# A change to a kernel

A Trainium2 kernel in raw Bass. Each change is traced through the code before it is run; then its result is given, and at the end why.

## The inputs

From the reference program:

~~~python
kernel_name = 'mk_metaformer_d2_conv_nchw128_r4_c515b0'
~~~

The reference program's inputs, by name, type and shape:

~~~text
x: float32 [4, 32, 28, 28]
L0_conv_w_shift1: float32 [32, 32, 1, 1]
L0_conv_w_add1: float32 [32, 32, 1, 1]
L0_conv_bn1_gamma: float32 [32]
L0_conv_bn1_beta: float32 [32]
L0_conv_bn1_mean: float32 [32]
L0_conv_bn1_var: float32 [32]
L0_conv_w_shift2: float32 [32, 32, 3, 3]
L0_conv_w_add2: float32 [32, 32, 3, 3]
L0_conv_bn2_gamma: float32 [32]
L0_conv_bn2_beta: float32 [32]
L0_conv_bn2_mean: float32 [32]
L0_conv_bn2_var: float32 [32]
L0_ffn_ffn_w1: float32 [33, 19, 32, 128]
L0_ffn_ffn_b1: float32 [33, 19, 128]
L0_ffn_ffn_w2: float32 [33, 19, 128, 32]
L0_ffn_ffn_b2: float32 [33, 19, 32]
L0_ffn_wq: float32 [33, 19, 32, 32]
L0_ffn_wk: float32 [33, 19, 32, 32]
L0_ffn_wv: float32 [33, 19, 32, 32]
L0_ffn_wo: float32 [33, 19, 32, 32]
L0_ffn_attn_mask: bool [33, 19]
L0_ffn_ffn_mask: bool [33, 19]
L1_conv_w1: float32 [32, 32, 3, 3]
L1_conv_b1: float32 [32]
L1_conv_w2: float32 [32, 32, 3, 3]
L1_conv_b2: float32 [32]
L1_conv_s_in: float32 [1]
L1_conv_s_a1: float32 [1]
L1_conv_s_a2: float32 [1]
L1_ffn_sigma: float32 [16]
L1_ffn_phi: float32 [1024, 16]
L1_ffn_M_u: float32 [4, 3, 32, 32]
L1_ffn_M_phi_plus: float32 [4, 16, 32, 32]
L1_ffn_M_phi_minus: float32 [4, 16, 32, 32]
L1_ffn_log_weights: float32 [4]
L1_ffn_gumbel: float32 [4]
~~~

## The kernel

This version passes the check below. Parts that the changes do not touch are left out, as marked.

~~~python
from contextlib import ExitStack
import concourse.bass as bass
from concourse import mybir
F32 = mybir.dt.float32
BF16 = mybir.dt.bfloat16
I32 = mybir.dt.int32
U32 = mybir.dt.uint32
U8 = mybir.dt.uint8
ALU = mybir.AluOpType
ACT = mybir.ActivationFunctionType
AX = mybir.AxisListType
ds = bass.ds
P = 128
NIMG, C, SIDE = 4, 32, 28
T = SIDE * SIDE
QU = T // 4
HT = T // 2
HROWS = SIDE // 2
PS_ = SIDE + 2
PADF = 904
# ... lines 21 to 27 stand in the diff
NPH = T // 2
SCALED = (9, 25, 2)
MIXED_AT = (9, 18)
QC, Q0 = (4 * QT, 3 * QT), (0, 4 * QT)
PR = 4
ADDS = (5, 4)
ADDED = (0, 5, 9)
# ... lines 35 to 40 stand in the diff
_c, CC = 0, {}
for _n, _w in (("bones", 128), ("vsel", 32), ("spread", 512), ("eps5", 1), ("eps6", 1), ("head", 0), ("ident", 128), ("nident", 128), ("sel1", 256), ("sel2", 256), ("corr", 128),
               ("perm", 128), ("zero", 128), ("ones", 128), ("dsel", 128), ("dmask", 1),
               ("iota", 4), ("blk4", NB), ("opw", NOPS)):
# ... lines 45 to 55 left out
def active_steps(e, code, step):
    def taken():
        return e.snap(code, min_val=0, max_val=4 * NB + 7)
    assert 2 + STEPS[0] * STEPS[1] >= NB
# ... lines 60 to 72 left out
def build(nc, x, par, con, ws1, wa1c, wa1r, ws2, wa2c, wa2r, amt, fmt, fwa, fwb, aw,
          cw1, cw2, phe, pho, mpp, mpm, mu, out):
    with ExitStack() as ctx:
        def sb(name, shape, dt=F32):
            return ctx.enter_context(nc.sbuf_tensor(name, shape, dt))
        def sem(name):
            return ctx.enter_context(nc.semaphore(name))
        PS = ctx.enter_context(nc.psum_tensor("PS", [P, 8, 512], F32))
        X = sb("X", [P, T]); XN = sb("XN", [P, T])
        TMP = sb("TMP", [P, NIMG * PS_ * PS_])
        XC, SQ, SD, RS = (TMP[:, n * T:n * T + T] for n in range(4))
        SDC = sb("SDC", [P, QU]); RSC = sb("RSC", [P, QU]); Y1 = sb("Y1", [P, T])
        H1P = sb("H1P", [P, PADF]); S2P = sb("S2P", [P, PADF])
        Y2R = TMP[:, :].rearrange("p (b t) -> p b t", b=NIMG)
        X1 = sb("X1", [P, T]); HSUM = sb("H", [P, PS_ * SIDE]); H = HSUM[:, 0:T]
        pool_ = sb("pool_", [P, 2 * NQ * T + NK * (NPH + 1)])
# ... lines 89 to 91 left out
        HIDT = arena[:, 0:4 * T].rearrange("p (n t) -> p n t", n=8)
        UEV = arena[:, 0:4 * T].rearrange("p (n t) -> p n t", n=8)
        HE = sb("HE", [P, NK, NPH])
        QZ = sb("QZ", [P, 4, T])
        Y1R = QZ
        PAR = sb("PAR", [P, PC["n"]]); CON = sb("CON", [P, CC["n"]])
        WS1 = sb("WS1", [P, P]); DMK = sb("DMK", [P, 1]); CORRN = sb("CORRN", [P, C])
        VSEL2 = sb("VSEL2", [P, 2, C]); SPR2 = sb("SPR2", [P, 512])
        WA1 = sb("WA1", [P, CQ]); WA1R = sb("WA1R", [P, C])
        WS2 = sb("WS2", [P, 9, P]); WA2 = sb("WA2", [P, 9 * CQ]); WA2R = sb("WA2R", [P, 9 * C])
        BN = sb("BN", [P, 24])
        AMT = sb("AMT", [P, NOPS * NB], U8); FMT = sb("FMT", [P, NOPS * NB], U8)
# ... lines 104 to 110 stand in the diff
        W4R = sb("W4R", [P, 4, C])
        VT = sb("VT", [P, NIMG, NQ * C])
        TOPS = sb("TOPS", [P, NQ, NIMG]); REST = sb("REST", [P, NQ, NIMG])
        MB = sb("MB", [P, NQ, P], BF16); MROW = sb("MROW", [P, T], BF16)
        IDB = sb("IDB", [P, QT], BF16); MINUS = sb("MINUS", [P, QT], BF16)
        CEN = sb("CEN", [P, P])
# ... lines 117 to 119 left out
        NUM = RS; DEN = SD
        PT = arena[:, 0:PR * NIMG * QC[0]].rearrange("p (n b t) -> p n b t", n=PR, b=NIMG)
        RISE = arena[:, 0:2 * NIMG * HT].rearrange("p (n b t) -> p n b t", n=2, b=NIMG)
        APART = arena[:, 8 * HT:9 * HT]
        ACC = arena[:, PR * NIMG * QC[0]:(PR + 1) * NIMG * QC[0]].rearrange("p (b t) -> p b t", b=NIMG)
        CW1 = sb("CW1", [P, 9 * P]); CW2 = sb("CW2", [P, 9 * P])
        CQ1 = sb("CQ1", [P, 9 * P], BF16); CQ2 = sb("CQ2", [P, 9 * P], BF16)
# ... lines 127 to 129 left out
        NMG = sb("NMG", [P, 1])
        WMX = sb("WMX", [P, 2]); WRW = sb("WRW", [P, 2]); QS = sb("QS", [P, 24])
        MPP = sb("MPP", [P, 4, P]); MPM = sb("MPM", [P, 4, P]); MSC = sb("MSC", [P, 4, P])
# ... lines 133 to 144 left out
        def con_(name, w=None, rows=P):
            a = CC[name]
            return CON[0:rows, a:a + (w or P)]
        def par_(name, i=0, w=1):
            return PAR[:, PC[name] + i:PC[name] + i + w]
        def half(ap, h):
            return ap[:, h * HT:(h + 1) * HT]
# ... lines 152 to 160 left out
        def bank(b, w=HT, rows_=slice(0, P)):
            return PS[rows_, b, 0:w]
# ... lines 163 to 170 left out
        SEL = {True: con_("sel1", 256).rearrange("p (c m) -> p c m", c=CQ),
               False: con_("sel2", 256).rearrange("p (c m) -> p c m", c=CQ)}
        def by_image(src, n, c0=0, w=None):
            return [(slice(32 * b, 32 * b + 32), bass.AP(src.tensor, c0 + 8 * n * b, [[32 * n, 4], [n, 8], [1, w or n]])) for b in range(NIMG)]
        s = {n: sem(n) for n in (
            "sp_woke idle_src corr_in y2_first act_half wa2r_in first_half vsel_made spread_in ws_rep x_low_in x_in par_in con_in wa1_in w_a_in sum_in mask_in ws2_in cw_in strip_in mst_in "
            "cen_ready sx_cent sx_sq ln_mean ln_cent ln_sq ln_var ln_sd ln_rs ln_bc ln_out con_mean con_head "
# ... lines 178 to 184 stand in the diff
        ).split()}
        ctx.enter_context(nc.allow_non_contiguous_dma("weights' rows are short"))
        block = ctx.enter_context(nc.Block())
        @block.sync
        def _(sp):
            sp.dma_start(half(X, 0), half(x, 0)).then_inc(s["x_in"], 16)
# ... lines 191 to 213 left out
            sp.dma_start(HE[:, :, :], bass.AP(phe.tensor, 0, [[1, P], [LE, NK], [1, NPH]])).then_inc(s["strip_in"], 16)
            sp.dma_start(SPR2[4:P, :], con[0:P - 4, CC["spread"]:CC["spread"] + 512]).then_inc(s["spread_in"], 16)
            sp.wait_ge(s["ring_free"], NG)
# ... lines 217 to 223 stand in the diff
                c = sp.snap(code, min_val=0, max_val=4 * NB + 7)
                op = NOPS - (sp.snap(raw, min_val=0, max_val=(NOPS + 1) * OPW - 1) >> OPW.bit_length() - 1)
                sp.reg_mov(which, (NB - (c >> 2)) * NOPS + op)
                w = sp.snap(which, min_val=0, max_val=NB * NOPS - 1)
# ... lines 228 to 247 stand in the diff
            for b in range(NIMG):
                for lag in range(3):
                    sp.dma_start(ULAG[32 * lag:32 * lag + 32, b, :], UPZ[32 * b:32 * b + 32, 2 - lag:2 - lag + T]).then_inc(s["lags_in"], 16)
# ... lines 251 to 258 left out
        def _(g):
# ... lines 260 to 272 left out
            g.tensor_tensor(CORRN[0:2 * C, :].rearrange("p (a c) -> p a c", a=4),
                            pair[:, :, 0, :], pair[:, :, 1, :], ALU.add).then_inc(s["corr_in"], 1)
# ... lines 275 to 285 left out
            g.memset(B2C[:, :], 0.0).then_inc(s["ffn_h"], 1)
            eye = con_("ident").rearrange("p (n m) -> p n m", n=4)
            g.tensor_tensor(STK[:, :], eye[:, 0, :], eye[:, 1, :], ALU.add).then_inc(s["stacked"], 1)
            for n in (2, 3):
                g.wait_ge(s["stacked"], n - 1)
                g.tensor_tensor(STK[:, :], STK[:, :], eye[:, n, :], ALU.add).then_inc(s["stacked"], 1)
            g.memset(MINUS[:, :], -1.0).then_inc(s["zeroed"], 1)
            g.tensor_copy(IDB[:, :], con_("ident", QT)).then_inc(s["zeroed"], 1)
            g.wait_ge(s["vsel_made"], 1)
            for e in range(2):
                g.tensor_copy(VSEL2[:, e, :].rearrange("p (b j) -> p b j", b=NIMG)[:, :, 4 * e:4 * e + 4],
                              con_("vsel", C).rearrange("p (b j) -> p b j", b=NIMG)[:, :, 4 * e:4 * e + 4]).then_inc(s["vsel_made"], 1)
            g.tensor_tensor(CEN[:, :], con_("ident"), con_("bones"), ALU.subtract).then_inc(s["cen_ready"], 1)
            g.wait_ge(s["ln_out"], 2)
# ... lines 300 to 305 left out
            g.memset(UPZ, 0.0).then_inc(s["zeroed"], 1)
            g.memset(URV, 0.0).then_inc(s["zeroed"], 1)
            g.wait_ge(s["q_xin"], 2)
# ... lines 309 to 317 stand in the diff
                w = EI if k else QU
                a.activation(SDC[:, 0:w], bank(2, w), ACT.Sqrt, bias=con_(eps, 1)).then_inc(s["ln_sd"], 1)
            def norm(k, eps):
                for h in range(2):
                    if k == 0:
                        a.wait_ge(s["ln_cent"], h + 1)
                    else:
                        a.wait_ge(s["ln_mean"], 2 * (k - k // 3) + h + 1)
                    a.activation(half(SQ, h), half(XC, h) if k == 0 else bank(h), ACT.Square).then_inc(s["ln_sq"], 1)
                deviations(k, eps)
            a.dma_start(half(X, 1), half(x, 1)).then_inc(s["x_low_in"], 16)
            a.wait_ge(s["con_head"], 16)
            a.activation(WSM[:, 44:45], con_("eps6", 1), ACT.Sqrt)
            norm(0, "eps6")
            a.wait_ge(s["par_in"], 80)
            a.activation(BN[:, 0:2], par_("va", 0, 2), ACT.Sqrt, bias=con_("eps5", 1)).then_inc(s["bn_sd"], 1)
# ... lines 334 to 338 left out
            a.activation(WSM[:, 44:45], con_("eps6", 1), ACT.Sqrt)
            for h in range(2):
                a.wait_ge(s["c1_done"], h + 1)
                a.activation(Y1R[:, 0:2, h * HT:h * HT + HT], PS[:, 4 - 4 * h:6 - 4 * h, 0:HT], ACT.Copy).then_inc(s["y1_ready"], 1)
# ... lines 343 to 370 left out
            a.activation(inner(3, 1, 1)[64:P, 0, :, :], grid(PS[64:P, 3, 0:HT]), ACT.Copy).then_inc(s["y2_ready"], 1)
            a.wait_ge(s["y2_ready"], 4)
            a.wait_ge(s["w_a_in"], 64)
            for n in range(9 * CQ):
# ... lines 375 to 379 left out
                if n == 52:
                    a.wait_ge(s["u_mixed"], 4)
                    for lag in range(3):
                        q = slice(32 * lag, 32 * lag + 32)
                        a.activation(MUL[q, :, :], MUS[q, :, C * lag:C * lag + C], ACT.Copy).then_inc(s["d_ready"], 1)
                if n in (63, 66):
                    i = (n - 63) // 3
                    a.wait_ge(s["cq_chain"], 2 * i + 2)
                    a.activation((CQ1, CQ2)[i][:, :], (CW1, CW2)[i][:, :], ACT.Identity, bias=NMG[:, 0:1]).then_inc(s["cq_done"], 1)
                if ON_ACT[g]:
                    a.wait_ge(s["ring_free"], g - RG + 1)
                    unit = RING[:, g % RG, :, :].rearrange("p b (r c) -> p b r c", r=SIDE)
                    if n == 1:
                        for h in range(2):
                            r = slice(h * HROWS, h * HROWS + HROWS)
                            a.activation(unit[:, :, r, :], window(0)[:, :, r, :], ACT.Abs,
                                         bias=WA2[:, n:n + 1], scale=-1.0).then_inc(s["act_unit" if h else "act_half"], 1)
                    else:
                        a.activation(unit, window(n // CQ), ACT.Abs, bias=WA2[:, n:n + 1], scale=-1.0).then_inc(s["act_unit"], 1)
            a.wait_ge(s["bn_ready"], 2)
            for h in range(2):
                a.wait_ge(s["adder_done"], 11 if h == 0 else 14)
                if h:
# ... lines 403 to 416 stand in the diff
                    for h in range(2):
                        a.wait_ge(s["att_proj"], k * 4 + (h + 3))
                        a.activation(half(QT_, h), bank(h), ACT.Copy).then_inc(s["q_done"], 1)
                    a.activation(WSM[:, 44:45], con_("eps6", 1), ACT.Exp)
                    for j in range(NQ):
                        for p in range(2):
# ... lines 423 to 425 left out
                            a.activation(RISE[0:QT, j % 2, 2 * p:2 * p + 2, :], PS[0:QT, 4 + 2 * p:6 + 2 * p, 0:HT],
                                         ACT.Relu).then_inc(s["rise_out"], 1)
                    a.wait_ge(s["v_proj"], k + 1)
                    a.activation(VT[0:QT, :, :], PS[0:QT, 4:8, 0:C * NQ], ACT.Copy).then_inc(s["v_done"], 1)
                    a.wait_ge(s["top_rows"], k * 2 + 1)
                    a.activation(MROW[:, 0:QC[0]], bank(6, QC[0]), ACT.Copy).then_inc(s["row_act"], 1)
                    def sums_out(ch):
                        a.wait_ge(s["pv_done"], k * 14 + (NQ * ch + NQ))
                        a.activation(NUM[:, Q0[ch]:Q0[ch] + QC[ch]], bank(6, QC[ch]), ACT.Copy).then_inc(s["num_out"], 1)
# ... lines 435 to 445 left out
                                         PS[0:QT, 2 * (u % 3):2 * (u % 3) + 2, 0:QC[ch]], ACT.Exp, scale=SCALE).then_inc(s["exp_done"], 1)
                        if st == NQ:
                            sums_out(0)
# ... lines 449 to 476 stand in the diff
                    a.wait_ge(s["cc_done"], 2 * i + h + 1)
                    a.activation(half(SQ, h), bank(4 + h), ACT.Relu, bias=QS[:, 10 + i:11 + i],
                                 scale=QS[:, 8 + i:9 + i]).then_inc(s["cv_relu"], 1)
            norm(3, "eps5")
# ... lines 481 to 483 left out
            a.wait_ge(s["ln_out"], 8)
            a.activation(UPZ[:, 2:2 + T], URV[:, 1023:1023 - T:-1], ACT.Copy).then_inc(s["u_plain"], 1)
            for u in range(64):
# ... lines 487 to 490 left out
                if u == 42:
                    a.wait_ge(s["g_made"], 1)
                    a.wait_ge(s["q_xin"], 2)
                    a.activation(GMIX[:, 0:3 * C], PS[:, 6, HT:HT + 3 * C], ACT.Copy).then_inc(s["g_out"], 1)
                    a.activation(GMIX[:, 3 * C:4 * C], PS[:, 7, HT:HT + C], ACT.Copy).then_inc(s["g_out"], 1)
        @block.vector
        def _(v):
# ... lines 498 to 504 left out
            def batch_norm(i):
                if i == 0:
                    v.wait_ge(s["sum_in"], 16 * 8)
                    bl(v.tensor_reduce(BN[:, 2:3], WA1R[:, :], AX.X, ALU.add))
                else:
                    v.wait_ge(s["wa2r_in"], 16 * 4)
                    bl(v.tensor_reduce(BN[:, 3:4], WA2R[:, :], AX.X, ALU.add))
# ... lines 512 to 519 left out
                v.tensor_tensor(BN[:, 10 + i:11 + i], BN[:, 14 + i:15 + i], par_("be", i), ALU.add).then_inc(s["bn_ready"], 1)
            def norm(k, src, dst, between=None, after=None):
                for h in range(2):
                    if k == 0:
# ... lines 524 to 530 stand in the diff
                        v.tensor_copy(half(XC, h), bank(h)).then_inc(s["ln_cent"], 1)
                if between:
                    between()
                v.wait_ge(s["ln_sd"], k + 1)
                w = EI if k else QU
                v.reciprocal(RSC[:, 0:w], SDC[:, 0:w]).then_inc(s["ln_rs"], 1)
                if after:
                    after()
                for h in range(2):
                    v.wait_ge(s["ln_bc"], 2 * k + h + 1)
                    v.tensor_tensor(dst(h), half(XC, h), bank(h), ALU.mult).then_inc(s["ln_out"], 1)
# ... lines 542 to 547 left out
            def gates():
                v.wait_ge(s["par_in"], 80)
                wl(v.tensor_tensor(WSM[:, 0:4], par_("lw", 0, 4), par_("gu", 0, 4), ALU.add))
                v.tensor_reduce(WSM[:, 13:14], WSM[:, 0:4], AX.X, ALU.max).then_inc(s["bn_chain"], 1)
                v.wait_ge(s["bn_chain"], 1)
                wl(v.tensor_scalar(WSM[:, 4:8], WSM[:, 0:4], WSM[:, 13:14], None, ALU.subtract))
            v.memset(XC[:, 0:QU], 0.0).then_inc(s["idle_src"], 1)
# ... lines 555 to 559 left out
            for h in range(2):
                v.wait_ge(s["c1_done"], h + 1)
                v.tensor_copy(Y1R[:, 2:4, h * HT:h * HT + HT], PS[:, 6 - 4 * h:8 - 4 * h, 0:HT]).then_inc(s["y1_dve"], 1)
# ... lines 563 to 579 left out
            v.tensor_reduce(WMX[:, 0:1], CW1[:, :], AX.X, ALU.max, apply_absolute_value=True).then_inc(s["wmx_part"], 1)
            v.tensor_reduce(WMX[:, 1:2], CW2[:, :], AX.X, ALU.max, apply_absolute_value=True).then_inc(s["wmx_part"], 1)
# ... lines 582 to 584 left out
            def look_ahead():
                v.scalar_tensor_tensor(lk, b4, PREV[0:1, :], kt, ALU.is_lt, ALU.mult)
                v.drain()
                v.tensor_reduce(NEXT[0:1, :], lk, AX.X, ALU.max)
                v.drain()
                v.tensor_tensor(NEXT[0:1, :], NEXT[0:1, :], con_("opw", NOPS, 1), ALU.add)
                v.drain()
# ... lines 592 to 606 left out
            v.tensor_tensor(WSM[:, 24:28], WSM[:, 32:36], WSM[:, 16:20], ALU.add).then_inc(s["w_soft"], 1)
# ... lines 608 to 613 left out
            def widest():
                v.wait_ge(s["wmx_rows"], 1)
                v.tensor_reduce(WRW[0:1, :], PS[0:1, 0, 0:256].rearrange("p (a b) -> p a b", a=2), AX.X, ALU.max).then_inc(s["wmx_row"], 1)
# ... lines 617 to 627 left out
            def box(step):
                if step == 0:
                    v.wait_ge(s["s2_ready"], 2)
                    v.tensor_tensor(hs, y2[:, :, 0:SIDE], y2[:, :, 1:1 + SIDE], ALU.add).then_inc(s["xs9_chain"], 1)
                else:
                    v.wait_ge(s["xs9_chain"], step)
                if step == 1:
                    v.tensor_tensor(hs, hs, y2[:, :, 2:2 + SIDE], ALU.add).then_inc(s["xs9_chain"], 1)
                if step == 2:
                    v.tensor_tensor(xs, hs[:, 0:SIDE, :], hs[:, 1:1 + SIDE, :], ALU.add).then_inc(s["xs9_chain"], 1)
                if step == 3:
                    v.tensor_tensor(xs, xs, hs[:, 2:2 + SIDE, :], ALU.add).then_inc(s["xs9_ready"], 1)
# ... lines 640 to 660 left out
            def u_mixers(i):
# ... lines 662 to 664 left out
                else:
                    v.scalar_tensor_tensor(MUS[:, i, :], MUR[:, i, :], WSM[:, 24 + i:25 + i], MUS[:, i - 1, :],
                                           ALU.mult, ALU.add).then_inc(s["u_mixed"], 1)
            def quantised(i, step):
# ... lines 669 to 672 left out
                if step == 1:
                    v.wait_ge(s["cq_chain"], 2 * i + 1)
                    v.tensor_scalar(src[:, :], src[:, :], 127.0, MAGIC, ALU.min, ALU.add).then_inc(s["cq_chain"], 1)
# ... lines 676 to 694 left out
            for c in range(2):
                n = 4 - c
                v.tensor_copy(inner(0, 1, n)[64 * c:64 * c + 64],
                              PS[64:128, 0:n, 0:HT].rearrange("p b (r c) -> p b r c", r=HROWS)).then_inc(s["y2_ready" if c else "y2_first"], 1)
            v.wait_ge(s["y2_ready"], 4)
            v.wait_ge(s["w_a_in"], 64)
            for n in range(9 * CQ):
# ... lines 702 to 723 left out
                if not ON_ACT[g]:
                    v.wait_ge(s["ring_free"], g - RG + 1)
                    unit = RING[:, g % RG, :, :].rearrange("p b (r c) -> p b r c", r=SIDE)
                    if n == 0:
                        for h in range(2):
                            r = slice(h * HROWS, h * HROWS + HROWS)
# ... lines 730 to 733 left out
            kl(v.scalar_tensor_tensor(KEYT[0:1, :], KEYT[0:1, :], 2.0, AMF[0:1, :], ALU.mult, ALU.add))
            kl(v.tensor_scalar(AMF[0:1, :], KEYT[0:1, :], 0.0, None, ALU.is_gt))
            af = AMF[0:1, :].rearrange("p (o b) -> p o b", o=NOPS)
            kl(v.tensor_tensor(af, af, b4, ALU.mult))
# ... lines 738 to 754 stand in the diff
                v.drain()
                v.tensor_reduce(KMAX[0:1, :], CAND[0:1, :], AX.X, ALU.max)
# ... lines 757 to 771 stand in the diff
                look_ahead()
                with v.If((c & 1) > 0):
                    k = v.snap(na, min_val=0, max_val=NB)
                    v.wait_ge(s["att_proj"], k * 4 + 1)
                    v.tensor_copy(half(KEYS, 0), bank(2)).then_inc(s["keys_done"], 1)
                    v.drain()
                    v.wait_ge(s["att_proj"], k * 4 + 2)
                    v.tensor_tensor(APART, bank(3), half(KEYS, 0), ALU.subtract).then_inc(s["keys_done"], 1)
                    v.tensor_copy(half(KEYS, 1), bank(3)).then_inc(s["keys_done"], 1)
                    for j in range(NQ):
                        for b in range(NIMG):
# ... lines 783 to 785 left out
                            v.sem_inc(s["top_go"], 1)
                            v.tensor_tensor_reduce(RISE[0:QT, j % 2, b, :], PS[0:QT, b, 0:HT], RISE[0:QT, j % 2, b, :], 1.0, -3.4e38,
                                                   ALU.add, ALU.max, TOPS[0:QT, j, b:b + 1]).then_inc(s["top_step"], 1)
# ... lines 789 to 799 left out
                    def added(ch, i):
# ... lines 801 to 804 left out
                        v.tensor_tensor(ACC[0:QT, :, 0:w], PT[0:QT, (st - 1) % PR, :, 0:w] if i == 1 else ACC[0:QT, :, 0:w],
                                        PT[0:QT, st % PR, :, 0:w], ALU.add).then_inc(s["acc_done"], 1)
# ... lines 807 to 815 left out
                    v.tensor_tensor(NUM[:, 0:QC[0]], NUM[:, 0:QC[0]], DEN[:, 0:QC[0]], ALU.mult).then_inc(s["att_scaled"], 1)
                    for i in range(2, ADDS[1] + 1):
                        added(1, i)
                    v.wait_ge(s["den_done"], k * 2 + 2)
                    v.reciprocal(DEN[:, QC[0]:T], bank(7, QC[1]))
# ... lines 821 to 840 stand in the diff
            def strip_step(g, odd):
                k = slice(4 * g, 4 * g + 4)
                if odd:
# ... lines 844 to 851 left out
            norm(2, X, lambda h: half(XN, h), None, first_strips)
            def hold(src, recip, low, high, tmp):
                ql(v.tensor_scalar(tmp, src, recip, low, ALU.mult, ALU.max))
                ql(v.tensor_scalar(tmp, tmp, high, MAGIC, ALU.min, ALU.add))
            v.wait_ge(s["pads"], 7)
            for h in range(2):
                v.wait_ge(s["ln_out"], 4 + h + 1)
                hold(half(XN, h), QS[:, 4:5], -128.0, 127.0, half(SD, h))
                v.tensor_scalar(rows(XQP, h, 1, 1), grid(half(SD, h)), -MAGIC, None, ALU.add).then_inc(s["q_xin"], 1)
            residual()
            for h in range(2):
                v.wait_ge(s["cv_relu"], h + 1)
                hold(half(SQ, h), QS[:, 5:6], 0.0, 255.0, half(XC, h))
                v.tensor_scalar(rows(HQP, h, 1, 1), grid(half(XC, h)), -MAGIC, None, ALU.add).then_inc(s["cv_q"], 1)
            for h in range(2):
                v.wait_ge(s["cv_relu"], 2 + h + 1)
                hold(half(SQ, h), QS[:, 6:7], 0.0, 255.0, half(SD, h))
                v.tensor_scalar(half(RS, h), half(SD, h), -MAGIC, par_("sc", 2), ALU.add, ALU.mult).then_inc(s["x3_ready"], 1)
            def summed():
                v.wait_ge(s["x3_ready"], 2)
                v.tensor_tensor(X1[:, :], X[:, :], RS[:, :], ALU.add).then_inc(s["x3_sum"], 1)
# ... lines 873 to 881 left out
            for u in range(64):
# ... lines 883 to 885 left out
                v.tensor_tensor(y[:, P:2 * P], low[:, 0:P], y[:, 0:P], ALU.add).then_inc(s["uev_sum"], 1)
                v.tensor_tensor(y[:, 2 * P:NPH], low[:, 0:QE], y[:, 2 * P:NPH], ALU.add).then_inc(s["uev_sum"], 1)
                v.wait_ge(s["uev_sum"], 2 * u + 1)
                v.tensor_tensor(y[:, P:2 * P], low[:, QE:QE + P], y[:, P:2 * P], ALU.add).then_inc(s["uev_dve"], 1)
# ... lines 890 to 902 left out
            x3 = X1[:, :].rearrange("p (t a) -> p t a", a=2)
            y = Y1[:, :].rearrange("p (t a) -> p t a", a=2)
            for a2 in range(2):
                v.wait_ge(s["mix_done"], 14 + 2 * a2)
                v.tensor_tensor(y[:, :, a2], x3[:, :, a2], bank(6 + a2), ALU.add).then_inc(s["y_ready"], 1)
        @block.tensor
        def _(t):
            def mm(out_, lhsT, rhs, start=True, stop=True):
                return t.matmul(out_, lhsT, rhs, start=start, stop=stop, skip_group_check=True)
# ... lines 912 to 917 stand in the diff
                if k:
                    for e in range(4):
                        q = 2 * h + e // 2
                        by = SPR2[:, :] if e % 2 else con_("spread", 512)
                        last = mm(PS[:, to + h, EI * e:EI * e + EI], by[:, P * q:P * q + P], RSC[:, 0:EI])
                    return last
                for q in (2 * h, 2 * h + 1):
                    last = mm(PS[:, to + h, QU * (q % 2):QU * (q % 2) + QU], con_("spread", 512)[:, P * q:P * q + P], RSC[:, :])
                return last
            def norm(k, src, ready=None, summed=None):
                if k == 1:
                    t.wait_ge(s["cen_ready"], 1)
                    t.wait_ge(s["vsel_made"], 3)
                    t.wait_ge(s["spread_in"], 17)
                for h in range(2):
                    if k == 0:
                        t.wait_ge(s["x_low_in" if h else "x_in"], 16)
                    if ready:
                        t.wait_ge(s[ready], h + 1)
                    if summed:
                        last = mm(bank(h), CEN[:, :], half(summed, h), False, True)
# ... lines 939 to 945 stand in the diff
                    last = variance(k, q)
                last.then_inc(s["ln_var"], 1)
                rest(k)
            def variance(k, q):
                if k:
                    for e in range(2):
                        last = mm(PS[32 * q:32 * q + 32, 2, 0:EI], VSEL2[:, e, :], eighth(SQ, 2 * q + e), e == 0, e == 1)
# ... lines 953 to 959 stand in the diff
                for h in range(2):
                    spread(k, h, 0).then_inc(s["ln_bc"], 1)
            t.wait_ge(s["idle_src"], 1)
            keep_warm(WARM["inputs"], XC)
            t.wait_ge(s["con_mean"], 16)
            norm(0, X)
            t.wait_ge(s["ws_rep"], 1)
            for h in range(2):
                t.wait_ge(s["ln_out"], h + 1)
                for b in range(NIMG):
                    q = slice(32 * b, 32 * b + 32)
                    last = mm(bank(4 - 4 * h + b), WS1[q, :], half(XN, h)[q, :])
# ... lines 972 to 1006 left out
            for tap in range(9):
                for h in range(2):
                    if tap == 0:
                        t.wait_ge(s["h1_ready"], h + 1)
                    for b in range(NIMG):
                        q = slice(32 * b, 32 * b + 32)
                        last = mm(grid(bank(b, HT, slice(64 * h, 64 * h + 64))), WS2[q, tap, 0:64],
                                  rows(H1P, h, tap // 3, tap % 3)[q], tap == 0, tap == 8)
            last.then_inc(s["c2_done"], 1)
            keep_warm(WARM["copies"], b=7)
            t.wait_ge(s["y2_ready"], 4)
            for h in range(2):
                for b in range(NIMG):
                    last = mm(grid(PS[32 * b:32 * b + 32, 4 + h, 0:HT]), CORRN[C * h:C * h + C, :], inner(b, h, 1)[C * h:C * h + C, 0, :, :])
                last.then_inc(s["s2_done"], 1)
            for n in range(9 * CQ):
                if n == 8:
                    t.wait_ge(s["wmx_part"], 2)
                    for i in range(2):
                        last = mm(PS[0:1, 0, 128 * i:128 * i + 128], WMX[:, i:i + 1], con_("ident"))
                    last.then_inc(s["wmx_rows"], 1)
                if n == 26:
                    t.wait_ge(s["wmx_row"], 1)
                    mm(PS[:, 1, 0:2], con_("ones", P, 1), WRW[0:1, :]).then_inc(s["wmx_bc"], 1)
                if n == 9 * CQ - 1:
                    t.wait_ge(s["xs9_ready"], 1)
                    for h in range(2):
                        mm(bank(6 + h), con_("ident"), half(XS9, h), False, False)
# ... lines 1035 to 1065 stand in the diff
                            for b in range(NIMG):
                                q = slice(32 * b, 32 * b + 32)
                                last = mm(bank(2 * i + h, HT, q), W4R[q, i, :], half(H, h)[q])
                            last.then_inc(s["att_proj"], 1)
                    def against(j, b, h):
                        q = slice(32 * b, 32 * b + 32)
                        return mm(PS[0:QT, 4 - 4 * h + b, 0:HT], QT_[q, QT * j:QT * j + QT], half(KEYS, 0)[q] if h else APART[q, :])
                    def rises(j, p):
                        if j:
                            t.wait_ge(s["rise_out"], k * 14 + (2 * j + p - 1))
                        elif p == 0:
                            t.wait_ge(s["q_done"], k * 2 + 1)
                            t.wait_ge(s["keys_done"], k * 3 + 2)
                        against(j, 2 * p, 0)
                        against(j, 2 * p + 1, 0).then_inc(s["sc_rise"], 1)
                    def values():
                        t.wait_ge(s["rise_out"], k * 14 + (2 * NQ - 1))
                        bridge(4)
                        keep_warm(WARM["rises"], b=4)
# ... lines 1085 to 1090 left out
                        last.then_inc(s["v_proj"], 1)
                    rises(0, 0)
                    rises(0, 1)
                    for j in range(NQ):
                        if j == 0:
                            t.wait_ge(s["q_done"], k * 2 + 2)
                            t.wait_ge(s["keys_done"], k * 3 + 3)
# ... lines 1098 to 1107 left out
                    t.wait_ge(s["v_done"], k + 1)
# ... lines 1109 to 1132 left out
                    def weigh(st):
# ... lines 1134 to 1140 left out
                        def sums(of, start, stop):
                            for b in range(NIMG):
                                last = mm(bank(7, QC[ch], slice(32 * b, 32 * b + 32)), con_("ones", C, QT), of[0:QT, b, 0:QC[ch]], start, stop)
                            return last
                        if i > ADDS[ch]:
                            sums(PT[:, st % PR, :, :], i == ADDS[ch] + 1, False)
                        if i == NQ - 1:
                            t.wait_ge(s["acc_done"], k * ADDED[2] + ADDED[ch + 1])
                            sums(ACC, False, True).then_inc(s["den_done"], 1)
                        for b in range(NIMG):
                            last = mm(bank(6, QC[ch], slice(32 * b, 32 * b + 32)), VT[0:QT, b, C * i:C * i + C],
# ... lines 1152 to 1159 left out
                    for ch in range(2):
                        if ch:
                            t.wait_ge(s["num_out"], k * 2 + 2)
                        bridge()
                        for b in range(NIMG):
# ... lines 1165 to 1203 stand in the diff
            rest(2)
            keep_warm(WARM["scaled"])
            t.wait_ge(s["cq_done"], 2)
            for i, (w, src) in enumerate(((CQ1, XQP), (CQ2, HQP))):
# ... lines 1208 to 1213 left out
                if i == 0:
                    t.wait_ge(s["ln_out"], 6)
                    t.wait_ge(s["x2_ready"], 1)
                    for h in range(2):
                        mm(bank(h), CEN[:, :], half(X, h), True, False)
            norm(3, X, "x3_ready", RS)
# ... lines 1220 to 1228 left out
            t.wait_ge(s["ln_out"], 7)
            for c in range(2):
                turned(c, 0)
            t.wait_ge(s["ln_out"], 8)
# ... lines 1233 to 1355 left out
        for col, name in (("g", "gamma"), ("be", "beta"), ("mu", "mean"), ("va", "var")):
# ... lines 1357 to 1405 left out
~~~

## The check

Each version is built for the chip and then run in the instruction-level simulator with its race detector on. The run must end, and the outputs must be finite and agree with the reference within bounds. A version can fail by a data race, a semaphore race, a deadlock, NaN or inf, wrong values, a read of memory that it has not written, or a refusal by the build. The simulator fills memory that was never written with NaN and refuses most reads of bytes that still belong to an earlier tile.

## Change 1, to the kernel above

~~~diff
--- before.py
+++ after.py
@@ -21,7 +21,7 @@
 EI = 98
 NB, NOPS, HID = 33, 19, 128
 STEPS = (4, 8)
-WARM = dict(inputs=6, means=4, squares=2, deviations=3, weights=8, scaled=4, exponentials=2, sums=2, copies=9, evictions=3, shifts=1, relus=3, values=1, further=8, rises=2, projections=2)
+WARM = dict(inputs=6, means=4, squares=2, deviations=3, scaled=4, exponentials=2, sums=2, copies=9, evictions=3, shifts=1, relus=3, values=1, further=8, rises=2, projections=8)
 OPW = 1024
 QT, NQ = 112, 7
 NK = 16
@@ -35,6 +35,7 @@
 LE, LO = NPH + 127, NPH + 128
 QE = NPH - 2 * P
 MAGIC = 12582912.0
+ROW = NPH + 16
 SCALE = float(C) ** -0.5
 SEGS = [(0, 49, 3), (49, 98, 2), (98, 196, 1), (196, 392, 0)]
 PC = dict(g=0, be=2, mu=4, va=6, cb=8, sc=10, lw=13, gu=17, sg=21, n=25)
@@ -104,7 +105,7 @@
         AMF = HSUM[:, 0:NOPS * NB]; KEYT = sb("KEYT", [P, NOPS * NB])
         LOOK = sb("LOOK", [P, NOPS * NB]); NEXT = sb("NEXT", [P, NOPS]); CAND = sb("CAND", [P, NOPS]); MX8 = sb("MX8", [P, 8])
         KMAX = sb("KMAX", [P, 1]); PREV = sb("PREV", [P, 1])
-        KINT = sb("KINT", [P, 1], I32); PINT = sb("PINT", [P, 1], I32)
+        TOK = sb("TOK", [P, 1]); KINT = sb("KINT", [P, 1], I32); PINT = sb("PINT", [P, 1], I32)
         W1R = sb("W1R", [P, HID + 1]); W2S = sb("W2S", [P, C + 1])
         B2C = sb("B2C", [P, 1])
         B1S = W2S[:, C:C + 1]; B2S = W1R[:, HID:HID + 1]
@@ -178,7 +179,7 @@
             "bn_sd bn_ready bn_chain pads zeroed c1_done y1_ready y1_dve ring_free dve_unit act_unit adder_done "
             "h1_ready c2_done y2_ready s2_done s2_ready xs9_ready xs9_chain h2_ready x1_tmp x1_ready "
             "key_chain key_ready row_done decided "
-            "ffn_wa ffn_wb att_w ffn_h1 hid_act hid_dve ffn_out ffn_h bias_kept att_proj keys_done q_done v_proj v_done "
+            "tok_mm tok_hid ffn_wa ffn_wb att_w ffn_h1 hid_act hid_dve ffn_out ffn_h bias_kept att_proj keys_done q_done v_proj v_done "
             "sc_rise sc_done rise_out top_go st_done top_step top_split top_rows row_act row_dve exp_done acc_done den_done pv_done num_out den_out att_scaled att_wo att_h "
             "wmx_part wmx_rows wmx_row wmx_bc q_sc q_chain cq_chain cq_done x2_ready q_xin cc_done cv_relu cv_q x3_ready x3_sum "
             "wexp w_fill w_soft u_mixed w_chain sg_ready d_chain d_ready taps_in stacked g_scaled g_made g_out ends_zero ends_in lags_in ut_done ut_act ut_dve ut_diff strip_diff u_plain u_first u_done uev_act uev_sum uev_dve mix_done y_ready stored"
@@ -217,7 +218,8 @@
             sp.dma_start(HO[:, :, :], bass.AP(pho.tensor, 0, [[1, P], [LO, NK], [1, NPH + 1]])).then_inc(s["strip_in"], 16)
             code = sp.alloc_register("sp_code"); which = sp.alloc_register("sp_which")
             raw = sp.alloc_register("sp_raw")
-            chosen = sp.alloc_register("sp_chosen")
+            ops = sp.alloc_register("sp_ops"); nf = sp.alloc_register("sp_nf")
+            sp.reg_mov(ops, 0); sp.reg_mov(nf, 0)
             def fetch():
                 sp.load(raw, KINT[0:1, 0:1], bass_reorder=False)
                 sp.reg_mov(code, sp.snap(raw) & (OPW - 1))
@@ -228,20 +230,19 @@
                 with sp.If((c & 1) > 0):
                     sp.dma_start(W4R[:, :, :].rearrange("p i m -> p (i m)"),
                                  aw[ds(w, 1), :, :].broadcast_to([NIMG, C, 4 * C])).then_inc(s["att_w"], 16)
-                    sp.nop()
+                    sp.reg_add(ops, ops, 1)
                 with sp.If((c & 2) > 0):
+                    sp.wait_ge(s["ffn_h"], sp.snap(nf, min_val=0, max_val=NB) * 2 + 1)
                     sp.dma_start(W1R[:, :],
                                  fwa[ds(w, 1), :, :].broadcast_to([NIMG, C, HID + 1])).then_inc(s["ffn_wa"], 16)
                     sp.dma_start(W2S[:, :], fwb[ds(w, 1), :, :].rearrange("a h d -> (a h) d")).then_inc(s["ffn_wb"], 16)
-                    sp.nop()
+                    sp.reg_add(ops, ops, 1)
+                    sp.reg_add(nf, nf, 1)
             sp.wait_ge(s["decided"], 1)
             fetch()
-            sp.reg_mov(chosen, 1)
             def step(c):
-                n = sp.snap(chosen, min_val=1, max_val=NB)
-                sp.wait_ge(s["decided"], n + 1)
+                sp.wait_ge(s["decided"], sp.snap(ops, min_val=1, max_val=2 * NB) + 1)
                 sp.sem_inc(s["sp_woke"], 1)
-                sp.reg_add(chosen, chosen, 1)
                 fetch()
             active_steps(sp, code, step)
             sp.wait_ge(s["u_plain"], 1)
@@ -309,9 +310,9 @@
             g.memset(ENDS, 0.0).then_inc(s["ends_zero"], 1)
         @block.scalar
         def _(a):
-            def squares(m):
+            def squares():
                 for h in range(2):
-                    a.wait_ge(s["sx_cent"], m * 2 + (h + 1))
+                    a.wait_ge(s["sx_cent"], h + 1)
                     a.activation(half(SQ, h), bank(4 + h), ACT.Square).then_inc(s["sx_sq"], 1)
             def deviations(k, eps):
                 a.wait_ge(s["ln_var"], k + 1)
@@ -403,14 +404,13 @@
                     a.wait_ge(s["ring_free"], NG)
                 a.activation(half(SQ, h), bank(6 + h), ACT.Relu, bias=BN[:, 11:12], scale=BN[:, 9:10]).then_inc(s["h2_ready"], 1)
             norm(1, "eps5")
-            squares(0)
             a.wait_ge(s["decided"], 1)
             code = a.alloc_register("a_code"); na = a.alloc_register("a_na"); nf = a.alloc_register("a_nf")
             a.load(code, KINT[0:1, 0:1], bass_reorder=False)
             a.reg_mov(code, a.snap(code) & (OPW - 1))
             a.reg_mov(na, 0); a.reg_mov(nf, 0)
-            chosen = a.alloc_register("a_chosen")
-            a.reg_mov(chosen, 1)
+            ops = a.alloc_register("a_ops")
+            a.reg_mov(ops, 0)
             def step(c):
                 with a.If((c & 1) > 0):
                     k = a.snap(na, min_val=0, max_val=NB)
@@ -449,28 +449,28 @@
                     sums_out(1)
                     a.wait_ge(s["att_wo"], k * 2 + 1)
                     a.activation(H[:, 0:QC[0]], bank(0, QC[0]), ACT.Copy).then_inc(s["att_h"], 1)
-                    a.reg_add(na, na, 1)
+                    a.reg_add(na, na, 1); a.reg_add(ops, ops, 1)
                 with a.If((c & 2) > 0):
                     k = a.snap(nf, min_val=0, max_val=NB)
                     a.activation(WSM[:, 44:45], con_("eps6", 1), ACT.Relu)
                     a.wait_ge(s["ffn_wa"], k * 16 + 16)
                     a.wait_ge(s["ffn_wb"], k * 16 + 16)
-                    for u in range(0, 8, 2):
+                    a.wait_ge(s["tok_mm"], k + 1)
+                    a.activation(TOK[:, :], PS[:, 7, 0:1], ACT.Relu, bias=B1S).then_inc(s["tok_hid"], 1)
+                    for u in (0, 2, 3, 4, 6):
                         a.wait_ge(s["ffn_h1"], k * 8 + (u + 1))
                         a.activation(HIDT[:, u, :], bank(u), ACT.Relu, bias=B1S).then_inc(s["hid_act"], 1)
                     a.wait_ge(s["bias_kept"], k + 1)
                     for h in range(2):
                         a.wait_ge(s["ffn_out"], k * 2 + (h + 1))
-                        a.activation(half(H, h), bank(h), ACT.Identity, bias=B2C[:, :]).then_inc(s["ffn_h"], 1)
-                    a.reg_add(nf, nf, 1)
-                n = a.snap(chosen, min_val=1, max_val=NB)
-                squares(n)
-                a.wait_ge(s["decided"], n + 1)
-                a.reg_add(chosen, chosen, 1)
+                        a.activation(half(H, h), bank(2 + h), ACT.Identity, bias=B2C[:, :]).then_inc(s["ffn_h"], 1)
+                    a.reg_add(nf, nf, 1); a.reg_add(ops, ops, 1)
+                a.wait_ge(s["decided"], a.snap(ops, min_val=1, max_val=2 * NB) + 1)
                 a.load(code, KINT[0:1, 0:1], bass_reorder=False)
                 a.reg_mov(code, a.snap(code) & (OPW - 1))
             active_steps(a, code, step)
             a.activation(WSM[:, 44:45], con_("eps6", 1), ACT.Sqrt)
+            squares()
             deviations(2, "eps6")
             for i in range(2):
                 for h in range(2):
@@ -524,7 +524,7 @@
                         v.wait_ge(s["ln_mean"], h + 1)
                         v.tensor_tensor(half(XC, h), half(src, h), bank(h), ALU.subtract).then_inc(s["ln_cent"], 1)
                     elif k == 2:
-                        v.wait_ge(s["sx_sq"], v.snap(chosen, min_val=1, max_val=NB + 1) * 2 + (h - 1))
+                        v.wait_ge(s["sx_sq"], h + 1)
                         v.tensor_copy(half(XC, h), bank(4 + h)).then_inc(s["ln_cent"], 1)
                     else:
                         v.wait_ge(s["ln_sq"], 2 * (k - k // 3) + h + 1)
@@ -738,17 +738,9 @@
             v.tensor_tensor(kt, kt, af, ALU.add).then_inc(s["key_ready"], 1)
             v.memset(PREV[0:1, :], 1e6).then_inc(s["key_ready"], 1)
             v.wait_ge(s["key_ready"], 2)
-            look_ahead()
-            for h in range(2):
-                v.wait_ge(s["h2_ready"], h + 1)
-                v.tensor_tensor(half(XC, h), half(SQ, h), half(XN, h), ALU.add).then_inc(s["x1_tmp"], 1)
-                v.wait_ge(s["x1_tmp"], h + 1)
-                v.scalar_tensor_tensor(half(X1, h), half(XC, h), 0.0, half(X, h), ALU.max, ALU.add).then_inc(s["x1_ready"], 1)
-            v.wait_ge(s["x1_ready"], 2)
-            norm(1, X1, lambda h: half(H, h))
-            def decide(count):
+            def decide(count, b):
                 v.wait_ge(s["row_done"], count)
-                row = PS[0:1, 6, 0:NOPS]
+                row = PS[0:1, b, ROW:ROW + NOPS]
                 v.tensor_reduce(KMAX[0:1, :], row, AX.X, ALU.max)
                 v.drain()
                 v.scalar_tensor_tensor(CAND[0:1, :], row, KMAX[0:1, :], NEXT[0:1, :], ALU.is_equal, ALU.mult)
@@ -757,15 +749,23 @@
                 v.drain()
                 v.tensor_copy(KINT[0:1, :], KMAX[0:1, :]).then_inc(s["decided"], 1)
                 v.drain()
+            look_ahead()
+            for h in range(2):
+                v.wait_ge(s["h2_ready"], h + 1)
+                v.tensor_tensor(half(XC, h), half(SQ, h), half(XN, h), ALU.add).then_inc(s["x1_tmp"], 1)
+                v.wait_ge(s["x1_tmp"], h + 1)
+                v.scalar_tensor_tensor(half(X1, h), half(XC, h), 0.0, half(X, h), ALU.max, ALU.add).then_inc(s["x1_ready"], 1)
+            v.wait_ge(s["x1_ready"], 2)
+            decide(1, 6)
+            norm(1, X1, lambda h: half(H, h))
             def residual():
                 v.tensor_tensor(X[:, :], X1[:, :], H[:, :], ALU.add).then_inc(s["x2_ready"], 1)
-            decide(1)
             code = v.alloc_register("v_code"); na = v.alloc_register("v_na"); nf = v.alloc_register("v_nf")
             v.wait_ge(s["decided"], 1)
             v.load(code, KINT[0:1, 0:1], bass_reorder=False)
             v.reg_mov(code, v.snap(code) & (OPW - 1))
-            chosen = v.alloc_register("v_chosen")
-            v.reg_mov(chosen, 1)
+            ops = v.alloc_register("v_ops")
+            v.reg_mov(ops, 0)
             v.reg_mov(na, 0); v.reg_mov(nf, 0)
             def step(c):
                 past()
@@ -821,20 +821,21 @@
                     v.drain()
                     v.wait_ge(s["att_wo"], k * 2 + 2)
                     v.tensor_tensor(H[:, QC[0]:T], DEN[:, QC[0]:T], bank(1, QC[1]), ALU.mult).then_inc(s["att_h"], 1)
-                    v.reg_add(na, na, 1)
+                    decide(v.snap(ops, min_val=0, max_val=2 * NB) + 2, 4)
+                    v.reg_add(na, na, 1); v.reg_add(ops, ops, 1)
                 with v.If((c & 2) > 0):
                     k = v.snap(nf, min_val=0, max_val=NB)
                     v.wait_ge(s["ffn_wa"], k * 16 + 16)
                     v.wait_ge(s["ffn_wb"], k * 16 + 16)
                     v.wait_ge(s["ffn_h"], k * 2 + 1)
                     v.tensor_copy(B2C[:, :], B2S).then_inc(s["bias_kept"], 1)
-                    for u in range(1, 8, 2):
+                    for u in (1, 5, 7):
                         v.wait_ge(s["ffn_h1"], k * 8 + (u + 1))
-                        v.tensor_scalar(HIDT[:, u, :], bank(u), B1S, 0.0, ALU.add, ALU.max).then_inc(s["hid_dve"], 1)
-                    v.reg_add(nf, nf, 1)
-                n = v.snap(chosen, min_val=1, max_val=NB)
-                decide(n + 1)
-                v.reg_add(chosen, chosen, 1)
+                        v.tensor_scalar(HIDT[:, u, :], bank(u % 7), B1S, 0.0, ALU.add, ALU.max).then_inc(s["hid_dve"], 1)
+                        if u == 1:
+                            decide(v.snap(ops, min_val=0, max_val=2 * NB) + 2, 7)
+                    v.reg_add(nf, nf, 1); v.reg_add(ops, ops, 1)
+                v.wait_ge(s["decided"], v.snap(ops, min_val=1, max_val=2 * NB) + 1)
                 v.load(code, KINT[0:1, 0:1], bass_reorder=False)
                 v.reg_mov(code, v.snap(code) & (OPW - 1))
             active_steps(v, code, step)
@@ -912,6 +913,8 @@
             def keep_warm(n, src=CON, b=3):
                 for _ in range(n):
                     mm(bank(b, QU), src[:, 0:P], src[:, 0:QU])
+            def token(col, by, b):
+                mm(PS[0:1, b, ROW:ROW + 32], col, by).then_inc(s["row_done"], 1)
             def bridge(b=3):
                 mm(bank(b, 1), con_("ident"), CON[:, 0:1])
             def spread(k, h, to):
@@ -939,7 +942,14 @@
                     else:
                         last = mm(bank(h), CEN[:, :] if k else con_("bones"), half(src, h))
                     last.then_inc(s["ln_mean"], 1)
-                keep_warm(WARM["squares" if k else "means"])
+                    if k == 1 and h == 0:
+                        token(X1[:, 0:1], con_("ident", 32), 6)
+                if k == 1:
+                    mm(bank(4), CEN[:, :], half(X1, 0), True, False)
+                elif k == 3:
+                    keep_warm(WARM["squares"])
+                else:
+                    keep_warm(WARM["means"])
                 for q in range(4):
                     if q % 2 == 0:
                         t.wait_ge(s["ln_sq"], 2 * (k - k // 3) + q // 2 + 1)
@@ -953,7 +963,10 @@
                     return last
                 return mm(PS[32 * q:32 * q + 32, 2, 0:QU], con_("vsel", C), quarter(SQ, q))
             def rest(k):
-                keep_warm(WARM["deviations"])
+                if k == 1:
+                    mm(bank(5), CEN[:, :], half(X1, 1), True, False)
+                else:
+                    keep_warm(WARM["deviations"])
                 if k == 0:
                     t.wait_ge(s["con_head"], 16)
                 t.wait_ge(s["ln_rs"], k + 1)
@@ -1035,31 +1048,21 @@
                 group(CQ + n, n == 0)
             keep_warm(WARM["relus"])
             norm(1, X1, "x1_ready")
-            t.wait_ge(s["ln_out"], 3)
-            def token_row(whole):
-                mm(PS[0:1, 6, 0:32], H[:, 0:1], con_("ident", 32)).then_inc(s["row_done"], 1)
-                for h in range(2):
-                    mm(bank(4 + h), CEN[:, :], half(X1, h), True, False)
-                    if h:
-                        whole()
-                    mm(bank(4 + h), CEN[:, :], half(H, h), False, True).then_inc(s["sx_cent"], 1)
-            token_row(lambda: t.wait_ge(s["ln_out"], 4))
+            t.wait_ge(s["ln_out"], 4)
             t.wait_ge(s["decided"], 1)
             code = t.alloc_register("t_code"); na = t.alloc_register("t_na"); nf = t.alloc_register("t_nf")
             t.load(code, KINT[0:1, 0:1], bass_reorder=False)
             t.reg_mov(code, t.snap(code) & (OPW - 1))
             t.reg_mov(na, 0); t.reg_mov(nf, 0)
-            chosen = t.alloc_register("t_chosen")
+            ops = t.alloc_register("t_ops")
             built = []
-            t.reg_mov(chosen, 1)
+            t.reg_mov(ops, 0)
             def step(c):
-                keep_warm(WARM["weights"])
                 with t.If((c & 1) > 0):
-                    k, n = t.snap(na, min_val=0, max_val=NB), t.snap(chosen, min_val=1, max_val=NB)
+                    k = t.snap(na, min_val=0, max_val=NB)
                     t.wait_ge(s["zeroed"], 4)
                     keep_warm(WARM["projections"])
                     t.wait_ge(s["att_w"], k * 16 + 16)
-                    t.wait_ge(s["sx_sq"], n * 2)
                     bridge()
                     for i in (1, 0):
                         for h in range(2):
@@ -1165,39 +1168,46 @@
                             q = slice(32 * b, 32 * b + 32)
                             last = mm(bank(ch, QC[ch], q), W4R[q, 3, :], NUM[q, Q0[ch]:Q0[ch] + QC[ch]])
                         last.then_inc(s["att_wo"], 1)
+                    token(NUM[0:C, 0:1], W4R[0:C, 3, :], 4)
                     keep_warm(WARM["sums"])
                     t.wait_ge(s["att_h"], k * 2 + 2)
-                    t.reg_add(na, na, 1)
+                    t.reg_add(na, na, 1); t.reg_add(ops, ops, 1)
                 with t.If((c & 2) > 0):
-                    k, n = t.snap(nf, min_val=0, max_val=NB), t.snap(chosen, min_val=1, max_val=NB)
+                    k = t.snap(nf, min_val=0, max_val=NB)
                     t.wait_ge(s["ffn_wa"], k * 16 + 16)
-                    t.wait_ge(s["sx_sq"], n * 2)
+                    mm(PS[:, 7, 0:1], W1R[0:C, 0:HID], H[0:C, 0:1]).then_inc(s["tok_mm"], 1)
                     for h in range(2):
                         for b in range(NIMG):
-                            q = slice(32 * b, 32 * b + 32)
-                            mm(bank(4 * h + b), W1R[q, 0:HID], half(H, h)[q]).then_inc(s["ffn_h1"], 1)
-                    for h in range(2):
-                        t.wait_ge(s["hid_act"], k * 4 + 2 * h + 2)
-                        t.wait_ge(s["hid_dve"], k * 4 + 2 * h + 2)
+                            u, q = 4 * h + b, slice(32 * b, 32 * b + 32)
+                            if u == 7:
+                                t.wait_ge(s["hid_act"], k * 5 + 1)
+                            mm(bank(u % 7), W1R[q, 0:HID], half(H, h)[q]).then_inc(s["ffn_h1"], 1)
                         if h == 0:
                             t.wait_ge(s["ffn_wb"], k * 16 + 16)
+                            t.wait_ge(s["tok_hid"], k + 1)
+                            mm(PS[0:1, 7, ROW:ROW + C], W1R[0:C, HID:HID + 1], con_("ident", C, C), True, False)
+                            mm(PS[0:1, 7, ROW:ROW + C], TOK[:, 0:1], W2S[:, 0:C], False, True).then_inc(s["row_done"], 1)
+                    for h in range(2):
+                        t.wait_ge(s["hid_act"], k * 5 + 2 * h + 3)
+                        t.wait_ge(s["hid_dve"], k * 3 + 2 * h + 1)
                         for b in range(NIMG):
-                            last = mm(PS[32 * b:32 * b + 32, h, 0:HT], W2S[:, 0:C], HIDT[:, 4 * h + b, :])
+                            last = mm(PS[32 * b:32 * b + 32, 2 + h, 0:HT], W2S[:, 0:C], HIDT[:, 4 * h + b, :])
                         last.then_inc(s["ffn_out"], 1)
-                    t.wait_ge(s["ffn_h"], k * 2 + 2)
-                    t.reg_add(nf, nf, 1)
-                n, f = t.snap(chosen, min_val=1, max_val=NB), t.snap(nf, min_val=0, max_val=NB)
-                built.append(n)
+                    t.reg_add(nf, nf, 1); t.reg_add(ops, ops, 1)
+                f, o = t.snap(nf, min_val=0, max_val=NB), t.snap(ops, min_val=1, max_val=2 * NB)
+                built.append(o)
                 if len(built) == 3:
                     keep_warm(WARM["further"])
-                token_row(lambda: t.wait_ge(s["ffn_h"], f * 2 + 1))
-                t.wait_ge(s["decided"], n + 1)
-                t.reg_add(chosen, chosen, 1)
+                for h in range(2):
+                    mm(bank(4 + h), CEN[:, :], half(X1, h), True, False)
+                t.wait_ge(s["ffn_h"], f * 2 + 1)
+                t.wait_ge(s["decided"], o + 1)
                 t.load(code, KINT[0:1, 0:1], bass_reorder=False)
                 t.reg_mov(code, t.snap(code) & (OPW - 1))
             active_steps(t, code, step)
-            n = t.snap(chosen, min_val=1, max_val=NB + 1)
-            t.wait_ge(s["sx_sq"], n * 2)
+            for h in range(2):
+                mm(bank(4 + h), CEN[:, :], half(H, h), False, True).then_inc(s["sx_cent"], 1)
+            t.wait_ge(s["sx_sq"], 2)
             for q in range(4):
                 last = variance(2, q)
             last.then_inc(s["ln_var"], 1)
~~~

### Trace

1. The hunks in order.
- `WARM` drops `weights` and sets `projections=8`. `ROW = NPH + 16` = 408. `TOK` is a new [P,1] tile. `tok_mm` and `tok_hid` are new semaphores.
- Sync: `ops` and `nf` replace `chosen`. A wait on `ffn_h` precedes the W1R/W2S loads.
- Scalar: `squares` moves behind the steps. `TOK` is written from bank 7. Units become 0, 2, 3, 4, 6. The FFN output is read from banks 2 and 3.
- Vector: `decide(count, b)` reads `PS[0:1, b, 408:427]`. It is called with bank 6 before `norm(1)`, with bank 4 in attention, and with bank 7 inside the FFN loop.
- Tensor: `token` writes 32 columns at 408. The X1 halves go into banks 4 and 5 in `norm(1)` and at the end of each step. The H halves come after the steps. Unit 7 uses bank 0.

2. First decision. `token(X1[:, 0:1], con_("ident", 32), 6)` follows `x1_ready >= 1`, which implies `h2_ready >= 1`, so ScalarE has read bank 6. Columns 408 to 439 lie inside 512. The value is X1 in place of the normalised H. Does the argmax change? Per token, the norm printed here subtracts a mean and multiplies by a positive reciprocal, so order is kept apart from rounding ties. `decide(1, 6)` waits for `row_done` 1, while TensorE then writes banks 1, 4, 2, 5 and 0. Bank 6 stays alone.

3. Counts. `row_done` is 1 after the first token. The first operation has ops=0 and waits for 2; with ops=5 it waits for 7. Each branch has one increment: the `token` in attention, or the second accumulating matmul in the FFN. `decided` follows, and Sync, ScalarE, VectorE and TensorE wait for the incremented `ops` + 1, which is 2 after the first operation. No count is off. The left-out lines hide whether one code may carry both bits.

4. FFN weights. Can Sync overwrite W1R while it is used, now that the decision is early? `ffn_h` starts at 1 from the B2C memset and gains 2 per FFN. The second load waits for 3, meaning both H halves are written. Those follow `ffn_out`, which follows all hidden units, the bias matmul and `bias_kept`. Every reader of W1R and W2S is finished. W4R is reloaded only after the attention `token`, which TensorE completes after its other W4R matmuls (the Trainium skill's TensorE page: matmuls complete in program order).

5. FFN banks.
- Units 0 to 6 go to banks 0 to 6. Unit 7 goes to bank 0 after `hid_act >= k*5 + 1`, which unit 0's read supplies.
- Output h=0 goes to bank 2 after `hid_act >= 3` (units 0, 2, 3) and `hid_dve >= 1` (unit 1). Output h=1 goes to bank 3 after 5 and 3, which covers units 4 to 7. For k=1 the values are 8, 4, 10 and 6, also consistent.
- Bank 7: `tok_mm`, then ScalarE reads column 0 and raises `tok_hid`, then TensorE writes the row, then VectorE reads it. TensorE writes only banks 4, 5, 6, 0, 2 and 3 meanwhile, then 4 and 5 for X1. Bank 7 is next written in a later step, behind `decided`. This path closes.

6. FFN deadlock check. VectorE stops after unit 1 for `row_done`, which needs `tok_hid` and `ffn_wb`. ScalarE writes TOK before unit 0. TensorE's wait in unit 7 needs only unit 0. There is no cycle. TOK has all 128 rows written before it is used, and the bias row reads W1R column 128 on 32 partitions, loaded by the DMA.

7. Attention token value. `token(NUM[0:C, 0:1], W4R[0:C, 3, :], 4)` gives NUM transposed times W, the same product as column 0 of the output for image 0. Column 0 belongs to chunk 0, which the printed `NUM *= DEN` scales first. The earlier exponent reads of bank 4 precede the weighted sums that lead here.

8. Attention, bank 4 afterwards. VectorE order:
`v.tensor_tensor(H[:, QC[0]:T], ...).then_inc(s["att_h"], 1)`
`decide(v.snap(ops, ...) + 2, 4)`
Inside `decide`, `tensor_reduce` reads `PS[0:1, 4, 408:427]`, then a drain, then `scalar_tensor_tensor` reads the same row again. Only later does `decided` rise.
TensorE order: the `token`, `keep_warm(WARM["sums"])` into bank 3, `t.wait_ge(s["att_h"], k * 2 + 2)`, two register adds, the untaken FFN branch, then
`mm(bank(4 + h), CEN[:, :], half(X1, h), True, False)`
and only after that `t.wait_ge(s["ffn_h"], f * 2 + 1)` and `t.wait_ge(s["decided"], o + 1)`.

9. Is there an edge between those reads and that matmul? For k=0 the second `att_h` increment can come from VectorE's last H multiply, which stands before `decide`. Value 2 therefore releases TensorE while the reduce is still to run or running. `ffn_h` and `decided` come after the bank 4 write. `row_done` points from TensorE to VectorE only. Nothing in the printed sequence orders them.

10. Do disjoint columns save it? The matmul writes columns 0 to 391 on partitions 0 to 127, and the reads take 408 to 426 on partition 0. No bytes overlap and the row's data survives. Yet both are bank 4, quadrant 0. The Trainium skill's PSUM page says a TensorE write and a VectorE read on one bank and quadrant at once raise a collision even at disjoint columns, with wrong data for the reader, so the guard must be by bank. The check names bank conflicts, and this one arises in any attention operation not followed by an FFN in the same step.

11. Remaining places. The final H matmuls follow `ffn_h` and `att_h` waits, and the X1 group is reopened with start in each step. `sx_cent` reaches 1 and 2, `squares()` waits for 1 and 2, and `norm(2)` waits for `sx_sq` 1 and 2. KINT is reloaded by each engine that reads it before it contributes to a row of the next step. `TOK` adds 4 bytes of data per partition.

12. Weighing. Values, counts and weight reuse hold. The one open place is TensorE's X1 write into bank 4, released by `att_h`, against the two reads of `decide(..., 4)`. No semaphore stands between them, so the forecast is a PSUM bank conflict reported as a data race. The reservation is that the bytes themselves are disjoint.

Verdict before the run: it fails with a data race (chance of passing: 20 in 100).

### Result

The version failed with a data race.

~~~text
PsumBankConflict: PSUM bank conflict (core 0): PE WRITE(PS) and the earlier DVE READ(PS) both use PSUM bank 4, partitions 0-31, and nothing orders them: the earlier instruction is DVE instruction #255 and engine PE is only synchronized with DVE instructions through #253.
Prior Instruction I-2934 : DVE TensorScalarPtr out=[dt.float32@CAND_set:[[19, 1], [1, 19]]] in=[dt.float32@PS_set+2456:[[4096, 1], [1, 19]], dt.float32@KMAX_set:[[1, 1], [1, 1]], dt.float32@NEXT_set:[[19, 1], [1, 19]]] op0=AluOpType.is_equal reverse0=False op1=AluOpType.mult reverse1=False apply_transpose=False is_tensor_scalar_addr=False is_scalar_tensor_tensor=True is_tensor_tensor_scan=False negate_second_output=False 
Current Instruction I-6084 :  PE Matmult out=[dt.float32@PS_set+2048:[[4096, 128], [1, 392]]] in=[dt.float32@H_set+392:[[840, 32], [1, 392]], dt.float32@W1R_set:[[129, 32], [1, 128]]] start_tensor_calc=True stop_tensor_calc=True tile_size=(32, 128) tile_position=(0, 0)  update:S[ffn_h1]++1
~~~

## Trying a fix

Steps 8 to 10 found the unguarded bank 4 reads, but named another writer. The earlier access is the `scalar_tensor_tensor` of `decide(..., 4)`: `PS_set+2456` is 4*512+408. The current one writes 392 columns from 2048, taking `half(H, 1)` and W1R and raising `ffn_h1`: FFN unit 4. One code therefore can carry both bits, the case step 10 excluded. `att_h` rises at the H multiply, before `decide`, so it releases unit 4, or the X1 matmul of an attention-only step, too early. The reads must precede that increment; moving `decide` ahead covers both writers without a new wait. Moving the FFN output to banks 2 and 3 also exposed `keep_warm(WARM["further"])`: it overwrites bank 3 before ScalarE is known to have read output h=1. Bank 6 is idle there.

~~~diff
--- before.py
+++ after.py
@@ -821,6 +821,6 @@
                     v.drain()
                     v.wait_ge(s["att_wo"], k * 2 + 2)
+                    decide(v.snap(ops, min_val=0, max_val=2 * NB) + 2, 4)
                     v.tensor_tensor(H[:, QC[0]:T], DEN[:, QC[0]:T], bank(1, QC[1]), ALU.mult).then_inc(s["att_h"], 1)
-                    decide(v.snap(ops, min_val=0, max_val=2 * NB) + 2, 4)
                     v.reg_add(na, na, 1); v.reg_add(ops, ops, 1)
                 with v.If((c & 2) > 0):
@@ -1198,5 +1198,5 @@
                 built.append(o)
                 if len(built) == 3:
-                    keep_warm(WARM["further"])
+                    keep_warm(WARM["further"], b=6)
                 for h in range(2):
                     mm(bank(4 + h), CEN[:, :], half(X1, h), True, False)
~~~

VectorE now finishes both row reads before the `att_h` increment that TensorE awaits, so neither unit 4 nor the X1 matmul can overtake them. The token depends on no H write, so no cycle appears, and all counts stay. Publishing `decided` before H is complete is safe where printed: TensorE still waits for `att_h`. Bank 6 was last read before `num_out` or `hid_act`, both awaited. Left-out lines and faults later in the FFN remain the risk. Chance of passing: 77 in 100.

The patched version passed the check.

The simulator run passes, so the reported conflict is gone; the patched version was not run on a chip. The swap cures it: both reads now precede the increment that releases TensorE. It gives up an overlap, since the H multiply waits for the token and the decision. "The reads must precede that increment" is too strong: a TensorE wait for `decided` before those writes would also serve. The bank 6 hunk was not tested alone, so it is not proven.

## Why change 1 failed

The rule that decides the case is in the message and in the Trainium skill's PSUM page: two engines on one bank and quadrant must be ordered, even at disjoint columns. On a chip an overlap raises a collision and can spoil the row that was read, so harm is possible, depending on timing.

In the passing kernel the row lay in bank 6, while TensorE went on to banks 4 and 5. It was decided at the step's end: VectorE raised `decided` after its reads, and Sync, ScalarE and TensorE waited for it before the next step.

The trace in hindsight. Steps 8 and 9 decided it: `att_h` frees TensorE before the bank 4 reads. Step 8, "the untaken FFN branch": in the failing run it is taken. Step 12, "The one open place is TensorE's X1 write": unit 4 is another, and it comes first. The X1 write after attention alone is the same gap, not reported; the patched version covers it. The doubt in step 3 about both bits is settled by inference from the message: a unit 4 of a later step would lie behind `decided`. Step 10, "The check names bank conflicts", is false of the printed check, which lists data races but no bank conflicts; it is the message that names one. Steps 5 and 12 missed the `keep_warm(WARM["further"])` write to bank 3; no message reports it, and the patched version moves it to bank 6.

To carry over. When a PSUM read moves to another bank or to another place in the order, list every later access to that bank and quadrant by another engine, through each branch that can run next, and find what orders it after the read itself, not only after the instruction before it.
